# Cross-attention prologue reordered to project text before audio, with first-batch bias, squares, norm and hi/lo work redistributed over the engines, and the Pool residual adds grouped in the batch step

A Trainium2 kernel in raw Bass, reviewed for correctness before it was run.

## The reference

~~~python
import numpy as np
import jax
import jax.numpy as jnp
def _softmax(x, axis=-1):
    return jax.nn.softmax(x, axis=axis)
def _gelu(x):
    return jax.nn.gelu(x, approximate=True)
def _silu(x):
    return jax.nn.silu(x)
def _sigmoid(x):
    return jax.nn.sigmoid(x)
def _layernorm(x, axis=-1, eps=1e-05):
    m = jnp.mean(x, axis=axis, keepdims=True)
    v = jnp.var(x, axis=axis, keepdims=True)
    return (x - m) / jnp.sqrt(v + eps)
def _scatter_add(tgt, idx, src, axis=0):
    return tgt.at[idx].add(src)
def _segment_sum(src, seg, n):
    return jax.ops.segment_sum(src, seg, n)
kernel_name = 'mk_xattn_seq_d1_seqx_r2_b455df'
def setup_inputs(seed: int=0):
    np.random.seed(seed)
    _w = jnp.asarray
    def _rec_inputs():
        import jax
        import jax.numpy as jnp
        _rk = jax.random.key(seed)
        x = -0.0003929 + 0.9999 * jax.random.normal(jax.random.fold_in(_rk, 1), (16, 512, 512), jnp.float32)
        _lenS = 512 - jax.random.randint(jax.random.fold_in(_rk, 7), (16,), 0, max(1, 512 // 4) + 1, jnp.int32)
        _lenS2 = 512 - jax.random.randint(jax.random.fold_in(_rk, 8), (16,), 0, max(1, 512 // 4) + 1, jnp.int32)
        _ctx_768P = jax.random.normal(jax.random.fold_in(_rk, 11), (16, 16, 384), jnp.float32)
        _ctx_768c = jax.random.dirichlet(jax.random.fold_in(_rk, 511), 0.3 * jnp.ones((16,), jnp.float32), (16, 512))
        _ctx_768t = jnp.einsum('bsk,bkd->bsd', _ctx_768c, _ctx_768P)
        _ctx_768t = _ctx_768t * jax.lax.rsqrt(jnp.mean(jnp.square(_ctx_768t)) + 1e-12) * 0.953939
        ctx_768 = -5.15168e-05 + 0.999825 * (_ctx_768t + 0.3 * jax.random.normal(jax.random.fold_in(_rk, 611), (16, 512, 384), jnp.float32))
        return (x, ctx_768)
    x, ctx_768 = _rec_inputs()
    def _L0_xattn_setup():
        import jax, jax.numpy as jnp
        import numpy as np
        D_TEXT, D_AUDIO, D_HID = (512, 384, 512)
        EPS = 1e-05
        def layer_norm(x, gamma, beta):
            mu = jnp.mean(x, axis=-1, keepdims=True)
            var = jnp.mean(jnp.square(x - mu), axis=-1, keepdims=True)
            return (x - mu) * jax.lax.rsqrt(var + EPS) * gamma + beta
        key = jax.random.key(seed)
        ks = jax.random.split(key, 8)
        B, L, S = (16, 512, 1024)
        def xavier(k, shape):
            bound = np.sqrt(6.0 / (shape[0] + shape[1]))
            return jax.random.uniform(k, shape, jnp.float32, -bound, bound)
        return {'H_l': jax.random.normal(ks[0], (B, L, D_TEXT), jnp.float32), 'H_a': jax.random.normal(ks[1], (B, S, D_AUDIO), jnp.float32), 'W_text': xavier(ks[2], (D_TEXT, D_HID)), 'b_text': jnp.zeros((D_HID,), jnp.float32), 'W_audio': xavier(ks[3], (D_AUDIO, D_HID)), 'b_audio': jnp.zeros((D_HID,), jnp.float32), 'W_out': xavier(ks[4], (D_HID, D_HID)), 'b_out': jnp.zeros((D_HID,), jnp.float32), 'g1': jnp.ones((D_HID,), jnp.float32), 'beta1': jnp.zeros((D_HID,), jnp.float32), 'g2': jnp.ones((D_HID,), jnp.float32), 'beta2': jnp.zeros((D_HID,), jnp.float32), 'g_out': jnp.ones((D_HID,), jnp.float32), 'beta_out': jnp.zeros((D_HID,), jnp.float32)}
    _L0_xattn_all = _L0_xattn_setup()
    _L0_xattn_in = {k: v for k, v in _L0_xattn_all.items() if k in ('W_text', 'b_text', 'W_audio', 'b_audio', 'W_out', 'b_out', 'g1', 'beta1', 'g2', 'beta2', 'g_out', 'beta_out')}
    del _L0_xattn_all
    return {'x': x, 'ctx_768': ctx_768, 'L0_xattn_W_text': _L0_xattn_in['W_text'], 'L0_xattn_b_text': _L0_xattn_in['b_text'], 'L0_xattn_W_audio': _L0_xattn_in['W_audio'], 'L0_xattn_b_audio': _L0_xattn_in['b_audio'], 'L0_xattn_W_out': _L0_xattn_in['W_out'], 'L0_xattn_b_out': _L0_xattn_in['b_out'], 'L0_xattn_g1': _L0_xattn_in['g1'], 'L0_xattn_beta1': _L0_xattn_in['beta1'], 'L0_xattn_g2': _L0_xattn_in['g2'], 'L0_xattn_beta2': _L0_xattn_in['beta2'], 'L0_xattn_g_out': _L0_xattn_in['g_out'], 'L0_xattn_beta_out': _L0_xattn_in['beta_out']}
def reference(x, ctx_768, L0_xattn_W_text, L0_xattn_b_text, L0_xattn_W_audio, L0_xattn_b_audio, L0_xattn_W_out, L0_xattn_b_out, L0_xattn_g1, L0_xattn_beta1, L0_xattn_g2, L0_xattn_beta2, L0_xattn_g_out, L0_xattn_beta_out):
    import jax
    import jax.numpy as jnp
    def _L0_xattn_ref(H_l, H_a, W_text, b_text, W_audio, b_audio, W_out, b_out, g1, beta1, g2, beta2, g_out, beta_out):
        import jax, jax.numpy as jnp
        import numpy as np
        D_TEXT, D_AUDIO, D_HID = (512, 384, 512)
        EPS = 1e-05
        def layer_norm(x, gamma, beta):
            mu = jnp.mean(x, axis=-1, keepdims=True)
            var = jnp.mean(jnp.square(x - mu), axis=-1, keepdims=True)
            return (x - mu) * jax.lax.rsqrt(var + EPS) * gamma + beta
        text_p = jnp.einsum('bld,dh->blh', H_l, W_text) + b_text
        audio_p = jnp.einsum('bsd,dh->bsh', H_a, W_audio) + b_audio
        Q = layer_norm(text_p, g1, beta1)
        K = layer_norm(audio_p, g2, beta2)
        V = audio_p
        scale = 1.0 / np.sqrt(D_HID).astype(np.float32)
        scores = jnp.einsum('blh,bsh->bls', Q, K) * scale
        alpha = jax.nn.softmax(scores, axis=-1)
        H_hyper = jnp.einsum('bls,bsh->blh', alpha, V)
        H_hyper = jnp.einsum('blh,hk->blk', H_hyper, W_out) + b_out
        return layer_norm(H_hyper + H_l, g_out, beta_out)
    x = _L0_xattn_ref(x, ctx_768, L0_xattn_W_text, L0_xattn_b_text, L0_xattn_W_audio, L0_xattn_b_audio, L0_xattn_W_out, L0_xattn_b_out, L0_xattn_g1, L0_xattn_beta1, L0_xattn_g2, L0_xattn_beta2, L0_xattn_g_out, L0_xattn_beta_out)
    return x
_drawn_inputs = setup_inputs
def setup_inputs(seed=0):
    import zlib
    import numpy as np
    out = dict(_drawn_inputs(seed))
    spreads = {'L0_xattn_b_text': (0.0, 0.521),
     'L0_xattn_b_audio': (0.0, 0.1),
     'L0_xattn_b_out': (0.0, 0.1),
     'L0_xattn_g1': (1.0, 0.2),
     'L0_xattn_beta1': (0.0, 0.511),
     'L0_xattn_g2': (1.0, 0.2),
     'L0_xattn_beta2': (0.0, 0.8),
     'L0_xattn_g_out': (1.0, 0.2),
     'L0_xattn_beta_out': (0.0, 0.1)}
    factors = {}
    for name, (base, spread) in spreads.items():
        noise = np.random.default_rng([zlib.crc32(name.encode()), seed]).standard_normal(out[name].shape)
        drawn = base * np.exp(spread * noise) if base else spread * noise
        out[name] = jnp.asarray(drawn.astype(out[name].dtype))
    for name, factor in factors.items():
        out[name] = (out[name] * factor).astype(out[name].dtype)
    return out
~~~

## The kernel before

This version passed the check below.

Parts that the change does not touch are left out, as marked.

~~~python
import concourse.bass as bass
from concourse import mybir
from contextlib import ExitStack
def cross_attention(nc, x_rows, x_cols, ctx_rows, ctx_cols, w_text, b_text, b_text_col, w_audio, w_audio_t, b_audio, b_audio_col,
                    w_out, b_out, g1, beta1, g2, beta2, g_out, beta_out, out):
    f32 = mybir.dt.float32
    f32r = mybir.dt.float32r
    ALU = mybir.AluOpType
    ACT = mybir.ActivationFunctionType
    AX = mybir.AxisListType
    P = 128
    BATCHES, _, ROWS_H = x_rows.shape
    H = w_out.shape[1]
    D = w_audio.shape[0]
    T = ROWS_H // H
    L = T * P
    KH = H // P
    KD = D // P
    assert T == 4 and KH == 4 and L == 512
    SCALE = float(H) ** -0.5
    EPS = 1e-5
    DMA = 16
# ... lines 23 to 25 left out
    with ctx:
        def sb(name, shape, dt=f32):
            return ctx.enter_context(nc.sbuf_tensor(name, shape, dt))
        def sem(name):
            return ctx.enter_context(nc.semaphore(name))
# ... lines 31 to 42 left out
        MINUS_HALF, EPSILON, ZERO, ONE = range(4)
# ... lines 44 to 60 left out
        y_bn, y_mv = sb("y_bn", [P, T, 6]), sb("y_mv", [P, T, 2])
        y_var, y_rstd = sb("y_var", [P, T]), sb("y_rstd", [P, T])
        y_mr, y_bias = sb("y_mr", [P, T]), sb("y_bias", [P, T])
        bank = [ctx.enter_context(nc.psum_tensor(f"bank{i}", [P, 512], f32)) for i in range(8)]
        A, B = bank[0:4], bank[4:8]
        wt_in, wa_in = q_raw, k_raw[:, 0:KD, :]
        wo_in, waT_in = work[:, :, :], c_in[:, :, :]
        ba_cols = y[:, :, 0:P]
        ba_row, bt_row = squares[:, 0, :], squares[:, 1, :]
        first_squares = xT_in
        s_wt = [sem(f"wt_landed{c}") for c in range(KH)]
        s_wa = [sem(f"wa_landed{c}") for c in range(KD)]
        s_xT0 = [sem(f"xT_of_batch0_landed{c}") for c in range(KH)]
        s_cT0 = [sem(f"cT_of_batch0_landed{c}") for c in range(KD)]
        s_wo, s_waT = sem("wo_landed"), sem("waT_landed")
        s_brows, s_rows = sem("projection_bias_rows_landed"), sem("output_rows_landed")
        s_ones, s_same = sem("ones_made"), sem("same_of_32_made")
        s_cols = sem("cols_landed")
        s_const = sem("constants_made")
# ... lines 80 to 93 left out
        class Side:
            def __init__(self, name, inT, in_hi, in_lo, w_hi, w_lo, chunks, raw, hi, lo, bias, g, beta):
                self.inT, self.in_hi, self.in_lo, self.w_hi, self.w_lo = inT, in_hi, in_lo, w_hi, w_lo
                self.chunks, self.raw, self.hi, self.lo = chunks, raw, hi, lo
# ... lines 98 to 130 left out
        def _(sp):
# ... lines 132 to 136 left out
                             .rearrange("p (c l) -> p c l", c=KD)).then_inc(s_cTin, DMA)
            def load_c(b):
                sp.dma_start(c_in[:, :, :], ctx_rows[b, :, :]
                             .rearrange("p (t d) -> p t d", t=T)).then_inc(s_cin, DMA)
            def load_x(b, t):
                sp.dma_start(y[:, t, :], x_rows[b, :, t * H:(t + 1) * H]).then_inc(s_xin[t], DMA)
            def store(b, t):
                sp.dma_start(out[b, :, t * H:(t + 1) * H], y[:, t, :]).then_inc(s_stored[t], DMA)
            for inp, src, w, w_src, landed, w_landed, chunks in (
                    (cT_in, ctx_cols, wa_in, w_audio, s_cT0, s_wa, KD),
                    (xT_in, x_cols, wt_in, w_text, s_xT0, s_wt, KH)):
                for c in range(chunks):
                    sp.dma_start(w[:, c, :], w_src[c * P:(c + 1) * P, :]).then_inc(w_landed[c], DMA)
                    sp.dma_start(inp[:, c, :], src[0, :, c * L:(c + 1) * L]).then_inc(landed[c], DMA)
            sp.wait_ge(s_cTlo, KD)
            load_cT(1)
            sp.wait_ge(text.fold_made, 2)
            load_xT(1)
            sp.wait_ge(s_wvmm, KD)
            load_c(0)
            sp.wait_ge(s_resmm, 1)
            for t in range(T):
                load_x(0, t)
            def step(b, next2=True):
                if next2:
                    sp.wait_ge(s_xTlo, done(b + 1, KH, KH - 1))
                    load_xT(b + 2)
                    sp.wait_ge(s_cTlo, done(b + 1, KD, KD - 1))
                    load_cT(b + 2)
                sp.wait_ge(s_clo, done(b, T, T - 1))
                load_c(b + 1)
                for t in range(T + 1):
                    if t < T:
                        sp.wait_ge(s_yout, done(b, T, t))
                        store(b, t)
                    if t:
                        sp.wait_ge(s_stored[t - 1], DMA * (b + 1))
                        load_x(b + 1, t - 1)
            def last_stores(b):
                for t in (1, 2, 3, 0):
                    if t:
                        sp.wait_ge(s_yout_last, t)
                    else:
                        sp.wait_ge(s_yout, done(b, T, 0))
                    store(b, t)
            step(0)
# ... lines 183 to 186 left out
            for t in range(T):
                sp.wait_ge(s_stored[t], DMA * BATCHES)
        @block.tensor
        def _(pe):
            def product(psum, pairs, chunks, before_chunk=lambda k: None, after_chunk=lambda k: None):
                for k in range(chunks):
                    before_chunk(k)
# ... lines 194 to 199 left out
            def halves(t, left_hi, left_lo, right_hi, right_lo):
# ... lines 201 to 203 left out
                return [(lh, rh), (lh, rl), (ll, rh)]
            def tile_product(t, left_hi, left_lo, right_hi, right_lo, chunks, psum, before_chunk=lambda k: None):
                return product(psum, halves(t, left_hi, left_lo, right_hi, right_lo), chunks, before_chunk)
            def project_as_cut(side, banks, in_hi_made, in_lo_made, w_hi_made, w_lo_made):
                for k in range(side.chunks):
                    for n in range(3):
# ... lines 210 to 215 left out
                        for c in range(KH):
# ... lines 217 to 219 left out
                            if k == side.chunks - 1 and n == 2:
                                last.then_inc(side.product_made, 1)
            def project(side, c, after_chunk=lambda k: None):
                product(B[c][:, :], halves(c, side.w_hi, side.w_lo, side.in_hi, side.in_lo), side.chunks,
# ... lines 224 to 236 left out
            def sum_partitions(side, b, bank, last_reader):
                pe.wait_ge(*last_reader)
                pe.wait_ge(side.fold_made, done(b, 2, 1))
                nc.tensor.matmul(bank[:, 0:L // 32], same_of_32[:, :], side.folded[:, :], start=True,
                                 stop=True).then_inc(side.summed, 1)
            def spread(side, b, bank):
                pe.wait_ge(side.diag_made, done(b, 2, 1))
                for diag in (diag_hi, diag_lo):
                    last = nc.tensor.matmul(bank[:, :], ones[:, :], diag[:, :, :].rearrange("p t i -> p (t i)"),
                                            start=(diag is diag_hi), stop=(diag is diag_lo))
                last.then_inc(side.spread, 1)
            def set_up_product(k, left, psum, ready):
                last = nc.tensor.matmul(psum, left, wo_in[:, k, :], start=(k == 0), stop=(k == KH - 1))
                if k == KH - 1:
                    last.then_inc(ready, 1)
            def first_scores():
                pe.wait_ge(s_res, 1)
                for k in range(KH):
                    pe.wait_ge(audio.lo_made, k + 1)
                    pe.wait_ge(text.lo_made, k + 1)
                    for t in range(T):
                        for n, (l, r) in enumerate(halves(t, qT_hi, qT_lo, kT_hi, kT_lo)):
# ... lines 259 to 262 left out
            def scores(b, after_tile=lambda t: None):
                pe.wait_ge(text.lo_made, done(b, KH, 0))
                def chunk(k):
                    pe.wait_ge(audio.lo_made, done(b, KH, k))
                    if k:
                        pe.wait_ge(text.lo_made, done(b, KH, k))
                for t in range(T):
                    tile_product(t, qT_hi, qT_lo, kT_hi, kT_lo, KH, A[t][:, :],
# ... lines 271 to 280 left out
            def probs_t_of_tile(b, t):
                pe.wait_ge(s_y, done(b - 1, T, T - 1))
                pe.wait_ge(s_exp, done(b, T, t))
                for j in range(T):
                    last = transpose_probs(b, t, j, B[j])
                    if t == T - 1:
                        last.then_inc(s_ptr, 1)
            def probs_ctx(b, i, by_tile=False, after_chunk=lambda k: None):
                pe.wait_ge(s_clo, done(b, T, T - 1))
                def chunk(j):
# ... lines 291 to 295 left out
                product(A[i][:, :], [(ch, ph), (cl, ph), (ch, pl)], T, chunk, after_chunk).then_inc(s_pcmm, 1)
            def output(b, tiles, next1=True):
                def chunk(k):
                    pe.wait_ge(s_pclo, done(b, KD, k))
                for t in tiles:
                    if next1:
                        pe.wait_ge(text.biased, done(b + 1, KH, t))
                    else:
                        pe.wait_ge(s_plo, done(b, T, T - 1))
                    tile_product(t, pcT_hi, pcT_lo, wv_hi, wv_lo, KD, B[t][:, :],
                                 chunk if t == 0 else lambda k: None).then_inc(s_omm, 1)
            project_as_cut(audio, B, s_cThi, s_cTlo, s_wahi, s_walo)
            project_as_cut(text, A, s_xThi, s_xTlo, s_wthi, s_wtlo)
            pe.wait_ge(s_waT, DMA)
            pe.wait_ge(s_wo, DMA)
            for i in range(KD):
                pe.wait_ge(audio.biased, i + 1)
                for k in range(KH):
                    set_up_product(k, waT_in[:, k, i * P:(i + 1) * P], B[i][:, :], s_wvmm)
                    if (i, k) == (1, 1):
                        sum_partitions(text, 0, A[3], (text.biased, KH))
                    elif (i, k) == (1, 3):
                        sum_partitions(audio, 0, B[3], (audio.biased, KH))
                    elif (i, k) == (2, 1):
                        pe.wait_ge(s_ones, 1)
                        spread(text, 0, A[3])
            spread(audio, 0, B[3])
            pe.wait_ge(s_bacols, 1)
            for k in range(KH):
                set_up_product(k, ba_cols[:, k, 0:P], A[0][:, :], s_resmm)
            pe.wait_ge(s_const, 5)
            def step(b, first=False):
                if first:
                    first_scores()
                else:
                    scores(b)
# ... lines 332 to 356 left out
        def _(act):
            def cut_xT(b, chunks):
                if 0 in chunks:
                    act.wait_ge(s_xTin, DMA * b)
                for c in chunks:
                    nc.scalar.activation(xT_hi[:, c, :], xT_in[:, c, :], ACT.Copy).then_inc(s_xThi, 1)
            def cut_cT(b):
                act.wait_ge(s_cTin, DMA * b)
                for c in range(KD):
                    nc.scalar.activation(cT_hi[:, c, :], cT_in[:, c, :], ACT.Copy).then_inc(s_cThi, 1)
            def first_hi(side, w, w_hi, w_col, landed, hi_made, w_hi_made):
                for c in range(side.chunks):
                    act.wait_ge(landed[c], DMA)
                    nc.scalar.activation(side.in_hi[:, c, :], side.inT[:, c, :], ACT.Copy).then_inc(hi_made, 1)
                    act.wait_ge(s_wmean, 2 * (w_col + c) + 2)
                    nc.scalar.activation(w_hi[:, c, :], w[:, c, :], ACT.Identity,
                                         bias=w_mean[:, w_col + c:w_col + c + 1]).then_inc(w_hi_made, 1)
            def cut_c(b):
                act.wait_ge(s_cin, DMA * (b + 1))
                for t in range(T):
                    nc.scalar.activation(c_hi[:, t, :], c_in[:, t, :], ACT.Copy).then_inc(s_chi, 1)
            def first_audio_bias(c):
                act.wait_ge(audio.product_made, c + 1)
                nc.scalar.activation(k_raw[:, c, :], B[c][:, :], ACT.Identity,
                                     bias=bias_cols[:, audio.bias, c:c + 1]).then_inc(audio.biased, 1)
            def square(side, b, chunks, squares=squares):
                if side is text and 0 in chunks and squares is not first_squares:
                    act.wait_ge(audio.fold_made, done(b, 2, 1))
                for c in chunks:
                    act.wait_ge(side.biased, done(b, KH, c))
                    nc.scalar.activation(squares[:, c, :], side.raw[:, c, :], ACT.Square).then_inc(side.squared, 1)
            def variance(side, b, bank):
                act.wait_ge(side.summed, done(b, 1, 0))
                for g in range(4):
                    group = slice(32 * g, 32 * g + 32)
                    nc.scalar.activation(side.var[group, :],
                                         bank[group, 0:L // 32].rearrange("p (t g) -> p g t", g=4)[:, g, :],
                                         ACT.Identity, scale=1.0 / H,
                                         bias=consts[group, EPSILON, 0:1]).then_inc(side.var_made, 1)
            def cut_rstd(side, b):
                act.wait_ge(side.rstd_made, done(b, 1, 0))
                nc.scalar.activation(side.rstd_hi[:, :], side.rstd[:, :], ACT.Copy).then_inc(side.rstd_hi_made, 1)
            def affine_chunk(side, b, c):
                act.wait_ge(side.normed, done(b, KH, c))
                nc.scalar.activation(side.raw[:, c, :], side.raw[:, c, :], ACT.Identity,
                                     scale=cols[:, side.g, c:c + 1],
                                     bias=cols[:, side.beta, c:c + 1]).then_inc(side.affine, 1)
            def cut_chunk(side, b, c):
                act.wait_ge(side.affine, done(b, KH, c))
                nc.scalar.activation(side.hi[:, c, :], side.raw[:, c, :], ACT.Copy).then_inc(side.hi_made, 1)
            def affine(side, b, chunks=range(KH + 1)):
                for c in chunks:
                    if c < KH:
                        affine_chunk(side, b, c)
                    if c:
                        cut_chunk(side, b, c - 1)
            def exps(b, tiles):
                for t in tiles:
                    act.wait_ge(s_sbias, done(b, T, t))
                    nc.scalar.activation(work[:, t, :], A[t][:, :], ACT.Exp, scale=SCALE,
                                         bias=s_bias[:, t:t + 1],
                                         accum_out=p_sum[:, t:t + 1]).then_inc(s_exp, 1)
            def probs_hi(b, banks):
                for j in range(T):
                    act.wait_ge(s_ptr, done(b, T, j))
                    nc.scalar.activation(pT_hi[:, j, :], banks[j][:, :], ACT.Copy).then_inc(s_phi, 1)
            def probs_ctx_hi(b, i):
                act.wait_ge(s_pcmm, done(b, KD, i))
                nc.scalar.activation(pcT_hi[:, i, :], A[i][:, :], ACT.Copy).then_inc(s_pchi, 1)
            def norm_y(b, tiles=range(T), by_tile=False):
                for t in tiles:
                    if by_tile or t == 0:
                        act.wait_ge(s_ybias, done(b, 1, t))
                    nc.scalar.activation(y[:, t, :], y[:, t, :], ACT.Identity, scale=y_rstd[:, t:t + 1],
                                         bias=y_bias[:, t:t + 1]).then_inc(s_yn, 1)
            first_hi(audio, wa_in, wa_hi, 0, s_cT0, s_cThi, s_wahi)
            first_hi(text, wt_in, wt_hi, KD, s_xT0, s_xThi, s_wthi)
            act.wait_ge(s_walo, KD)
            act.wait_ge(s_bcent, 2)
            first_audio_bias(0)
            for c in range(1, KH):
                first_audio_bias(c)
                square(audio, 0, (c - 1,))
            square(audio, 0, (KH - 1,))
            act.wait_ge(s_xTlo, KH)
            square(text, 0, range(KH), first_squares)
            act.wait_ge(s_const, 4)
            variance(text, 0, A[3])
            cut_rstd(text, 0)
            variance(audio, 0, B[3])
            cut_rstd(audio, 0)
            for c in range(3):
                affine_chunk(text, 0, c)
                cut_chunk(text, 0, c)
            affine_chunk(audio, 0, 0)
            affine_chunk(text, 0, 3)
            affine_chunk(audio, 0, 1)
            cut_chunk(text, 0, 3)
            affine_chunk(audio, 0, 2)
            affine_chunk(audio, 0, 3)
            for i in range(KD):
                act.wait_ge(s_wvmm, i + 1)
                nc.scalar.activation(wv_hi[:, i, :], B[i][:, :], ACT.Copy).then_inc(s_wvhi, 1)
            cut_xT(1, range(KH))
            def step(b, first=False, next1=True, next2=True):
                if next1:
                    if not first:
                        act.wait_ge(s_omm, done(b - 1, T, T - 1))
                    cut_cT(b + 1)
                if not next1:
# ... lines 467 to 505 left out
        def _(dve):
            def f(ap):
                return ap.bitcast(f32)
            def row_mean(row, col, landed, landed_at):
# ... lines 510 to 512 left out
                nc.vector.tensor_scalar(w_mean[:, col:col + 1], w_mean[:, col:col + 1], -1.0 / H, None,
                                        ALU.mult).then_inc(s_wmean, 1)
            def first_lo(side, w, w_col, w_landed, hi_made, lo_made, w_hi_made, w_lo_made):
                for c in range(side.chunks):
                    col = w_col + c
                    row_mean(w[:, c, :], col, w_landed[c], DMA)
                    dve.wait_ge(hi_made, c + 1)
                    nc.vector.tensor_tensor(side.in_lo[:, c, :], side.inT[:, c, :], f(side.in_hi[:, c, :]),
                                            ALU.subtract).then_inc(lo_made, 1)
                    dve.wait_ge(w_hi_made, c + 1)
                    nc.vector.scalar_tensor_tensor(out=side.w_lo[:, c, :], in0=w[:, c, :],
                                                   scalar=w_mean[:, col:col + 1],
                                                   in1=f(side.w_hi[:, c, :]), op0=ALU.add,
                                                   op1=ALU.subtract).then_inc(w_lo_made, 1)
            def centre_bias(side, row, column, col):
                row_mean(row, col, s_brows, 2 * DMA)
                dve.wait_ge(s_wmean, 2 * col + 2)
                nc.vector.tensor_scalar(bias_cols[:, side.bias, :], cols[:, column, :], w_mean[:, col:col + 1], None,
                                        ALU.add).then_inc(s_bcent, 1)
            def cut_xT(b, chunks):
                for c in chunks:
                    dve.wait_ge(s_xThi, done(b, KH, c))
                    nc.vector.tensor_tensor(xT_lo[:, c, :], xT_in[:, c, :], f(xT_hi[:, c, :]),
                                            ALU.subtract).then_inc(s_xTlo, 1)
            def cut_cT(b):
                for c in range(KD):
                    dve.wait_ge(s_cThi, done(b, KD, c))
                    nc.vector.tensor_tensor(cT_lo[:, c, :], cT_in[:, c, :], f(cT_hi[:, c, :]),
                                            ALU.subtract).then_inc(s_cTlo, 1)
            def cut_c(b, t):
                dve.wait_ge(s_chi, done(b, T, t))
                nc.vector.tensor_tensor(c_lo[:, t, :], c_in[:, t, :], f(c_hi[:, t, :]),
                                        ALU.subtract).then_inc(s_clo, 1)
            def add_bias(side, b, chunks, banks=B):
                for c in chunks:
                    dve.wait_ge(side.product_made, done(b, KH, c))
                    nc.vector.tensor_scalar(side.raw[:, c, :], banks[c][:, :],
                                            bias_cols[:, side.bias, c:c + 1], None,
                                            ALU.add).then_inc(side.biased, 1)
            def add_first_squares():
                for c in range(1, KH):
                    dve.wait_ge(text.squared, c + 1)
                    if c > 1:
                        dve.wait_ge(text.added, c - 1)
                    nc.vector.tensor_tensor(first_squares[:, 0, :], first_squares[:, 0, :], first_squares[:, c, :],
                                            ALU.add).then_inc(text.added, 1)
            def first_key_hi(c):
                dve.wait_ge(audio.affine, c + 1)
                nc.vector.tensor_copy(kT_hi[:, c, :], k_raw[:, c, :]).then_inc(audio.hi_made, 1)
            def fold(side, b, squares=squares):
                u32 = mybir.dt.uint32
                dve.wait_ge(side.added, done(b, KH - 1, KH - 2))
                nc.vector.transpose(squares[:, 1, :].bitcast(u32), squares[:, 0, :].bitcast(u32)).then_inc(side.fold_made, 1)
                dve.wait_ge(side.fold_made, done(b, 2, 0))
                nc.vector.reduce_sum(side.folded[:, :], squares[:, 1, :].rearrange("p (n i) -> p n i", i=32),
                                     AX.X).then_inc(side.fold_made, 1)
            def diagonals(side, b):
                for diag, column, made in ((diag_hi, side.rstd, side.rstd_made), (diag_lo, side.rstd_lo, side.rstd_lo_made)):
                    dve.wait_ge(made, done(b, 1, 0))
                    nc.vector.tensor_tensor(diag[:, :, :],
                                            ident[:, :].rearrange("p (o i) -> p o i", o=1).broadcast_to([P, T, P]),
                                            column[:, :].rearrange("p (t o) -> p t o", o=1).broadcast_to([P, T, P]),
                                            ALU.mult).then_inc(side.diag_made, 1)
            def norm(side, b, c, bank=A[3]):
                if c == 0:
                    dve.wait_ge(side.spread, done(b, 1, 0))
                nc.vector.tensor_tensor(side.raw[:, c, :], side.raw[:, c, :], bank[:, :],
                                        ALU.mult).then_inc(side.normed, 1)
            def cut(side, b, c):
                dve.wait_ge(side.hi_made, done(b, KH, c))
                nc.vector.tensor_tensor(side.lo[:, c, :], side.raw[:, c, :], f(side.hi[:, c, :]),
                                        ALU.subtract).then_inc(side.lo_made, 1)
            def score_max(b, t):
                dve.wait_ge(s_smm, done(b, T, t))
# ... lines 587 to 590 left out
            def inverse_sums(b):
                dve.wait_ge(s_exp, done(b, T, T - 1))
                nc.vector.reciprocal(p_inv[:, :], p_sum[:, :]).then_inc(s_pinv, 1)
            def probs_lo(b, banks):
                for j in range(T):
                    dve.wait_ge(s_phi, done(b, T, j))
                    nc.vector.tensor_tensor(pT_lo[:, j, :], banks[j][:, :], f(pT_hi[:, j, :]),
                                            ALU.subtract).then_inc(s_plo, 1)
            def probs_ctx_lo(b, i):
                dve.wait_ge(s_pchi, done(b, KD, i))
                nc.vector.tensor_tensor(pcT_lo[:, i, :], A[i][:, :], f(pcT_hi[:, i, :]),
                                        ALU.subtract).then_inc(s_pclo, 1)
            def scale_and_shift(b, t):
                dve.wait_ge(s_yn, done(b, T, t))
                nc.vector.tensor_tensor(y[:, t, :], y[:, t, :], go_row[:, :], ALU.mult).then_inc(s_yg_last, 1)
                dve.wait_ge(s_yg_last, t)
                nc.vector.tensor_tensor(y[:, t, :], y[:, t, :], be_row[:, :], ALU.add).then_inc(s_yout_last, 1)
            def output_rows(b, t):
                if t == 0:
# ... lines 610 to 612 left out
                nc.vector.scalar_tensor_tensor(out=y[:, t, :], in0=B[t][:, :], scalar=p_inv[:, t:t + 1],
                                               in1=y[:, t, :], op0=ALU.mult, op1=ALU.add).then_inc(s_y, 1)
                dve.wait_ge(s_y, done(b, T, t))
                nc.vector.bn_stats(y_bn[:, t, :], y[:, t, :]).then_inc(s_ybn, 1)
                dve.wait_ge(s_walo, 1)
                dve.wait_ge(s_ybn, done(b, T, t))
                nc.vector.bn_aggr(y_mv[:, t, :], y_bn[:, t, :]).then_inc(s_ymv, 1)
            dve.wait_ge(s_const, 4)
            nc.vector.tensor_copy(ones[:, :], consts[:, ONE, 0:1].broadcast_to([P, P])).then_inc(s_ones, 1)
            dve.wait_ge(s_const, 5)
            same = same_of_32[:, :].rearrange("p (g i) -> p g i", i=32)
            nc.vector.reduce_sum(same[:, 0, :], ident[:, :].rearrange("p (g i) -> p i g", i=32),
                                 AX.X).then_inc(s_same, 1)
            dve.wait_ge(s_same, 1)
            nc.vector.tensor_copy(same[:, 1:4, :], same[:, 0:1, :].broadcast_to([P, 3, 32])).then_inc(s_same, 1)
            dve.wait_ge(s_same, 2)
            first_lo(audio, wa_in, 0, s_wa, s_cThi, s_cTlo, s_wahi, s_walo)
            first_lo(text, wt_in, KD, s_wt, s_xThi, s_xTlo, s_wthi, s_wtlo)
            dve.wait_ge(s_cols, 6 * DMA)
            centre_bias(audio, ba_row, BA, KD + KH)
            centre_bias(text, bt_row, BT, KD + KH + 1)
            nc.vector.tensor_copy(ba_cols, cols[:, BA, :].rearrange("p (c o) -> p c o", o=1)
                                  .broadcast_to([P, KH, P])).then_inc(s_bacols, 1)
            dve.wait_ge(s_bcent, 2)
            dve.wait_ge(s_wtlo, KH)
            add_bias(text, 0, range(KH), A)
            add_first_squares()
            fold(text, 0, first_squares)
            fold(audio, 0)
            diagonals(text, 0)
            norm(text, 0, 0)
            diagonals(audio, 0)
            for c in range(1, KH):
                norm(text, 0, c)
            cut(text, 0, 0)
            norm(audio, 0, 0, B[3])
            norm(audio, 0, 1, B[3])
            first_key_hi(0)
            dve.wait_ge(s_rows, 3 * DMA)
            dve.wait_ge(s_resmm, 1)
            nc.vector.tensor_tensor(res_row[:, :], A[0][:, :], res_row[:, :], ALU.add).then_inc(s_res, 1)
            cut(text, 0, 1)
            norm(audio, 0, 2, B[3])
            first_key_hi(1)
            norm(audio, 0, 3, B[3])
            cut(text, 0, 2)
            first_key_hi(2)
            first_key_hi(3)
            cut(text, 0, 3)
            for i in range(KD):
                dve.wait_ge(s_wvhi, i + 1)
                nc.vector.tensor_tensor(wv_lo[:, i, :], B[i][:, :], f(wv_hi[:, i, :]),
                                        ALU.subtract).then_inc(s_wvlo, 1)
            cut_xT(1, range(KH))
            def step(b, first=False, next1=True):
                if first:
                    cut_cT(b + 1)
                score_max(b, 0)
# ... lines 671 to 732 left out
        def _(pool):
            nc.gpsimd.memset(ident[:, :], 0.0).then_inc(s_ident0, 1)
            for const, value in ((MINUS_HALF, -0.5), (EPSILON, EPS), (ZERO, 0.0), (ONE, 1.0)):
                nc.gpsimd.memset(consts[:, const, :], value).then_inc(s_const, 1)
            pool.wait_ge(s_ident0, 1)
            nc.gpsimd.affine_select(out=ident[:, :], in_=ident[:, :], compare_op=ALU.not_equal, fill=1.0,
                                    base=0, pattern=[[-1, P]], channel_multiplier=1).then_inc(s_const, 1)
            for row, v in ((ba_row, b_audio), (bt_row, b_text)):
                pool.dma_start(row, v.rearrange("(a h) -> a h", a=1).partition_broadcast(P)).then_inc(s_brows, DMA)
            for i, v in enumerate((g1, beta1, g2, beta2, b_audio_col, b_text_col)):
                pool.dma_start(cols[:, i, :], v).then_inc(s_cols, DMA)
            pool.dma_start(waT_in, w_audio_t.rearrange("(c p) d -> p c d", p=P)).then_inc(s_waT, DMA)
            pool.dma_start(wo_in, w_out.rearrange("(c p) h -> p c h", p=P)).then_inc(s_wo, DMA)
            for row, v in ((res_row, b_out), (go_row, g_out), (be_row, beta_out)):
                pool.dma_start(row[:, :], v.rearrange("(a h) -> a h", a=1).partition_broadcast(P)).then_inc(s_rows, DMA)
            def add_squares(side, b):
                for c in range(1, KH):
                    pool.wait_ge(side.squared, done(b, KH, c))
                    if c > 1:
                        pool.wait_ge(side.added, done(b, KH - 1, c - 2))
                    nc.gpsimd.tensor_tensor(squares[:, 0, :], squares[:, 0, :], squares[:, c, :],
                                            ALU.add).then_inc(side.added, 1)
            def inverse_deviation(side, b):
                pool.wait_ge(side.var_made, done(b, 4, 3))
                nc.gpsimd.tensor_tensor(side.rstd[:, :], side.var[:, :], consts[:, MINUS_HALF, :],
                                        ALU.pow).then_inc(side.rstd_made, 1)
                pool.wait_ge(side.rstd_hi_made, done(b, 1, 0))
                nc.gpsimd.tensor_tensor(side.rstd_lo[:, :], side.rstd[:, :], side.rstd_hi[:, :].bitcast(f32),
                                        ALU.subtract).then_inc(side.rstd_lo_made, 1)
            def add_residual(b, tiles):
                for t in tiles:
                    pool.wait_ge(s_xin[t], DMA * (b + 1))
                    nc.gpsimd.tensor_tensor(y[:, t, :], y[:, t, :], res_row[:, :], ALU.add).then_inc(s_xres, 1)
            def norms(b, n, t):
                nc.gpsimd.tensor_tensor(y_var[:, t], y_mv[:, t, 1], consts[:, EPSILON, t], ALU.add).then_inc(s_yvar, 1)
                pool.wait_ge(s_yvar, done(b, 1, n))
                nc.gpsimd.tensor_tensor(y_rstd[:, t], y_var[:, t], consts[:, MINUS_HALF, t],
                                        ALU.pow).then_inc(s_yrs, 1)
                pool.wait_ge(s_yrs, done(b, 1, n))
                nc.gpsimd.tensor_tensor(y_mr[:, t], y_mv[:, t, 0], y_rstd[:, t], ALU.mult).then_inc(s_ymr, 1)
                pool.wait_ge(s_ymr, done(b, 1, n))
                nc.gpsimd.tensor_tensor(y_bias[:, t], consts[:, ZERO, t], y_mr[:, t],
                                        ALU.subtract).then_inc(s_ybias, 1)
            def scale_and_shift(b, t):
                pool.wait_ge(s_yn, done(b, T, t))
                nc.gpsimd.tensor_tensor(y[:, t, :], y[:, t, :], go_row[:, :], ALU.mult).then_inc(s_yg, 1)
                pool.wait_ge(s_yg, done(b, T, t))
                nc.gpsimd.tensor_tensor(y[:, t, :], y[:, t, :], be_row[:, :], ALU.add).then_inc(s_yout, 1)
            def finish(b):
                pool.wait_ge(s_ymv, done(b, T, T - 1))
                norms(b, 0, slice(0, T))
                for t in range(T):
                    scale_and_shift(b, t)
            def finish_last(b):
                for t in range(T):
                    pool.wait_ge(s_ymv, done(b, T, t))
                    norms(b, t, slice(t, t + 1))
                scale_and_shift(b, 0)
            pool.wait_ge(s_const, 5)
            add_squares(audio, 0)
            inverse_deviation(text, 0)
            inverse_deviation(audio, 0)
            for c in range(KH):
                pool.wait_ge(audio.hi_made, c + 1)
                nc.gpsimd.tensor_tensor(kT_lo[:, c, :], k_raw[:, c, :], kT_hi[:, c, :].bitcast(f32),
                                        ALU.subtract).then_inc(audio.lo_made, 1)
            pool.wait_ge(s_res, 1)
            def step(b, first=False, next1=True):
                if not first:
                    finish(b - 1)
                if next1:
                    add_squares(audio, b + 1)
                    inverse_deviation(audio, b + 1)
                add_residual(b, (0,))
                if next1:
                    add_squares(text, b + 1)
                    inverse_deviation(text, b + 1)
                add_residual(b, (1, 2, 3))
            step(0, first=True)
            with pool.Fori(1, BATCHES - 1) as b:
                step(b)
            step(BATCHES - 1, next1=False)
            finish_last(BATCHES - 1)
def kernel(**inputs):
    import numpy as _np
    import concourse.bacc as _bacc
    from concourse import mybir as _mybir
    from concourse.bass_utils import run_bass_kernel_spmd as _run
    P = 128
# ... lines 822 to 842 left out
    for name, a in given.items():
        a = _np.ascontiguousarray(a)
        arrays[f"in_{name}"] = a
        aps[name] = nc.dram_tensor(f"in_{name}", a.shape, _mybir.dt.from_np(a.dtype), kind="ExternalInput").ap()
    n, r, d = x.shape
    aps["out"] = nc.dram_tensor("out_rows", (n, P, (r // P) * d), _mybir.dt.float32, kind="ExternalOutput").ap()
# ... lines 849 to 852 left out
~~~

## The change

The change makes batch 0 project the text side first into banks B and the audio side second into banks A. Text squares and their adds on Pool can then proceed while the audio low halves are still being cut. ScalarE adds the first biases and makes the squares for both sides through one helper. The audio squares borrow `xT_in`, the query low halves go to Pool and the key low halves to VectorE. In the batch step Pool now finishes both deviations before adding the residual to all four tiles.

~~~diff
--- before.py
+++ after.py
@@ -66,9 +66,9 @@
         wt_in, wa_in = q_raw, k_raw[:, 0:KD, :]
         wo_in, waT_in = work[:, :, :], c_in[:, :, :]
         ba_cols = y[:, :, 0:P]
         ba_row, bt_row = squares[:, 0, :], squares[:, 1, :]
-        first_squares = xT_in
+        audio_squares0 = xT_in
         s_wt = [sem(f"wt_landed{c}") for c in range(KH)]
         s_wa = [sem(f"wa_landed{c}") for c in range(KD)]
         s_xT0 = [sem(f"xT_of_batch0_landed{c}") for c in range(KH)]
         s_cT0 = [sem(f"cT_of_batch0_landed{c}") for c in range(KD)]
@@ -142,16 +142,16 @@
                 sp.dma_start(y[:, t, :], x_rows[b, :, t * H:(t + 1) * H]).then_inc(s_xin[t], DMA)
             def store(b, t):
                 sp.dma_start(out[b, :, t * H:(t + 1) * H], y[:, t, :]).then_inc(s_stored[t], DMA)
             for inp, src, w, w_src, landed, w_landed, chunks in (
-                    (cT_in, ctx_cols, wa_in, w_audio, s_cT0, s_wa, KD),
-                    (xT_in, x_cols, wt_in, w_text, s_xT0, s_wt, KH)):
+                    (xT_in, x_cols, wt_in, w_text, s_xT0, s_wt, KH),
+                    (cT_in, ctx_cols, wa_in, w_audio, s_cT0, s_wa, KD)):
                 for c in range(chunks):
                     sp.dma_start(w[:, c, :], w_src[c * P:(c + 1) * P, :]).then_inc(w_landed[c], DMA)
                     sp.dma_start(inp[:, c, :], src[0, :, c * L:(c + 1) * L]).then_inc(landed[c], DMA)
             sp.wait_ge(s_cTlo, KD)
             load_cT(1)
-            sp.wait_ge(text.fold_made, 2)
+            sp.wait_ge(audio.fold_made, 2)
             load_xT(1)
             sp.wait_ge(s_wvmm, KD)
             load_c(0)
             sp.wait_ge(s_resmm, 1)
@@ -303,24 +303,24 @@
                     else:
                         pe.wait_ge(s_plo, done(b, T, T - 1))
                     tile_product(t, pcT_hi, pcT_lo, wv_hi, wv_lo, KD, B[t][:, :],
                                  chunk if t == 0 else lambda k: None).then_inc(s_omm, 1)
-            project_as_cut(audio, B, s_cThi, s_cTlo, s_wahi, s_walo)
-            project_as_cut(text, A, s_xThi, s_xTlo, s_wthi, s_wtlo)
+            project_as_cut(text, B, s_xThi, s_xTlo, s_wthi, s_wtlo)
+            project_as_cut(audio, A, s_cThi, s_cTlo, s_wahi, s_walo)
             pe.wait_ge(s_waT, DMA)
             pe.wait_ge(s_wo, DMA)
+            sum_partitions(text, 0, B[3], (text.biased, KH))
             for i in range(KD):
-                pe.wait_ge(audio.biased, i + 1)
+                pe.wait_ge(text.biased, i + 1)
                 for k in range(KH):
                     set_up_product(k, waT_in[:, k, i * P:(i + 1) * P], B[i][:, :], s_wvmm)
-                    if (i, k) == (1, 1):
-                        sum_partitions(text, 0, A[3], (text.biased, KH))
+                    if (i, k) == (1, 0):
+                        pe.wait_ge(s_ones, 1)
+                        spread(text, 0, B[3])
                     elif (i, k) == (1, 3):
-                        sum_partitions(audio, 0, B[3], (audio.biased, KH))
-                    elif (i, k) == (2, 1):
-                        pe.wait_ge(s_ones, 1)
-                        spread(text, 0, A[3])
-            spread(audio, 0, B[3])
+                        sum_partitions(audio, 0, A[3], (audio.biased, KH))
+                    elif (i, k) == (2, 3):
+                        spread(audio, 0, A[3])
             pe.wait_ge(s_bacols, 1)
             for k in range(KH):
                 set_up_product(k, ba_cols[:, k, 0:P], A[0][:, :], s_resmm)
             pe.wait_ge(s_const, 5)
@@ -374,14 +374,18 @@
             def cut_c(b):
                 act.wait_ge(s_cin, DMA * (b + 1))
                 for t in range(T):
                     nc.scalar.activation(c_hi[:, t, :], c_in[:, t, :], ACT.Copy).then_inc(s_chi, 1)
-            def first_audio_bias(c):
-                act.wait_ge(audio.product_made, c + 1)
-                nc.scalar.activation(k_raw[:, c, :], B[c][:, :], ACT.Identity,
-                                     bias=bias_cols[:, audio.bias, c:c + 1]).then_inc(audio.biased, 1)
-            def square(side, b, chunks, squares=squares):
-                if side is text and 0 in chunks and squares is not first_squares:
+            def first_bias_and_squares(side, banks, squares):
+                for c in range(KH + 1):
+                    if c < KH:
+                        act.wait_ge(side.product_made, c + 1)
+                        nc.scalar.activation(side.raw[:, c, :], banks[c][:, :], ACT.Identity,
+                                             bias=bias_cols[:, side.bias, c:c + 1]).then_inc(side.biased, 1)
+                    if c:
+                        square(side, 0, (c - 1,), squares, first=True)
+            def square(side, b, chunks, squares=squares, first=False):
+                if side is text and 0 in chunks and not first:
                     act.wait_ge(audio.fold_made, done(b, 2, 1))
                 for c in chunks:
                     act.wait_ge(side.biased, done(b, KH, c))
                     nc.scalar.activation(squares[:, c, :], side.raw[:, c, :], ACT.Square).then_inc(side.squared, 1)
@@ -428,33 +432,27 @@
                     if by_tile or t == 0:
                         act.wait_ge(s_ybias, done(b, 1, t))
                     nc.scalar.activation(y[:, t, :], y[:, t, :], ACT.Identity, scale=y_rstd[:, t:t + 1],
                                          bias=y_bias[:, t:t + 1]).then_inc(s_yn, 1)
-            first_hi(audio, wa_in, wa_hi, 0, s_cT0, s_cThi, s_wahi)
-            first_hi(text, wt_in, wt_hi, KD, s_xT0, s_xThi, s_wthi)
+            first_hi(text, wt_in, wt_hi, 0, s_xT0, s_xThi, s_wthi)
+            first_hi(audio, wa_in, wa_hi, KH + 2, s_cT0, s_cThi, s_wahi)
+            act.wait_ge(s_wtlo, KH)
+            act.wait_ge(s_bcent, 2)
+            first_bias_and_squares(text, B, squares)
             act.wait_ge(s_walo, KD)
-            act.wait_ge(s_bcent, 2)
-            first_audio_bias(0)
-            for c in range(1, KH):
-                first_audio_bias(c)
-                square(audio, 0, (c - 1,))
-            square(audio, 0, (KH - 1,))
             act.wait_ge(s_xTlo, KH)
-            square(text, 0, range(KH), first_squares)
             act.wait_ge(s_const, 4)
-            variance(text, 0, A[3])
+            variance(text, 0, B[3])
+            first_bias_and_squares(audio, A, audio_squares0)
             cut_rstd(text, 0)
-            variance(audio, 0, B[3])
-            cut_rstd(audio, 0)
-            for c in range(3):
+            for c in range(KH):
                 affine_chunk(text, 0, c)
+                if c == 1:
+                    variance(audio, 0, A[3])
+                if c == 2:
+                    cut_rstd(audio, 0)
                 cut_chunk(text, 0, c)
-            affine_chunk(audio, 0, 0)
-            affine_chunk(text, 0, 3)
-            affine_chunk(audio, 0, 1)
-            cut_chunk(text, 0, 3)
-            affine_chunk(audio, 0, 2)
-            affine_chunk(audio, 0, 3)
+            affine(audio, 0)
             for i in range(KD):
                 act.wait_ge(s_wvmm, i + 1)
                 nc.scalar.activation(wv_hi[:, i, :], B[i][:, :], ACT.Copy).then_inc(s_wvhi, 1)
             cut_xT(1, range(KH))
@@ -548,18 +546,15 @@
                     dve.wait_ge(side.product_made, done(b, KH, c))
                     nc.vector.tensor_scalar(side.raw[:, c, :], banks[c][:, :],
                                             bias_cols[:, side.bias, c:c + 1], None,
                                             ALU.add).then_inc(side.biased, 1)
-            def add_first_squares():
+            def add_audio_squares0():
                 for c in range(1, KH):
-                    dve.wait_ge(text.squared, c + 1)
+                    dve.wait_ge(audio.squared, c + 1)
                     if c > 1:
-                        dve.wait_ge(text.added, c - 1)
-                    nc.vector.tensor_tensor(first_squares[:, 0, :], first_squares[:, 0, :], first_squares[:, c, :],
-                                            ALU.add).then_inc(text.added, 1)
-            def first_key_hi(c):
-                dve.wait_ge(audio.affine, c + 1)
-                nc.vector.tensor_copy(kT_hi[:, c, :], k_raw[:, c, :]).then_inc(audio.hi_made, 1)
+                        dve.wait_ge(audio.added, c - 1)
+                    nc.vector.tensor_tensor(audio_squares0[:, 0, :], audio_squares0[:, 0, :], audio_squares0[:, c, :],
+                                            ALU.add).then_inc(audio.added, 1)
             def fold(side, b, squares=squares):
                 u32 = mybir.dt.uint32
                 dve.wait_ge(side.added, done(b, KH - 1, KH - 2))
                 nc.vector.transpose(squares[:, 1, :].bitcast(u32), squares[:, 0, :].bitcast(u32)).then_inc(side.fold_made, 1)
@@ -625,41 +620,33 @@
                                  AX.X).then_inc(s_same, 1)
             dve.wait_ge(s_same, 1)
             nc.vector.tensor_copy(same[:, 1:4, :], same[:, 0:1, :].broadcast_to([P, 3, 32])).then_inc(s_same, 1)
             dve.wait_ge(s_same, 2)
-            first_lo(audio, wa_in, 0, s_wa, s_cThi, s_cTlo, s_wahi, s_walo)
-            first_lo(text, wt_in, KD, s_wt, s_xThi, s_xTlo, s_wthi, s_wtlo)
+            first_lo(text, wt_in, 0, s_wt, s_xThi, s_xTlo, s_wthi, s_wtlo)
             dve.wait_ge(s_cols, 6 * DMA)
-            centre_bias(audio, ba_row, BA, KD + KH)
-            centre_bias(text, bt_row, BT, KD + KH + 1)
+            centre_bias(text, bt_row, BT, KH)
+            centre_bias(audio, ba_row, BA, KH + 1)
             nc.vector.tensor_copy(ba_cols, cols[:, BA, :].rearrange("p (c o) -> p c o", o=1)
                                   .broadcast_to([P, KH, P])).then_inc(s_bacols, 1)
-            dve.wait_ge(s_bcent, 2)
-            dve.wait_ge(s_wtlo, KH)
-            add_bias(text, 0, range(KH), A)
-            add_first_squares()
-            fold(text, 0, first_squares)
-            fold(audio, 0)
+            first_lo(audio, wa_in, KH + 2, s_wa, s_cThi, s_cTlo, s_wahi, s_walo)
+            fold(text, 0)
             diagonals(text, 0)
-            norm(text, 0, 0)
+            for c in range(KH):
+                norm(text, 0, c, B[3])
+            add_audio_squares0()
+            fold(audio, 0, audio_squares0)
             diagonals(audio, 0)
-            for c in range(1, KH):
-                norm(text, 0, c)
-            cut(text, 0, 0)
-            norm(audio, 0, 0, B[3])
-            norm(audio, 0, 1, B[3])
-            first_key_hi(0)
+            norm(audio, 0, 0)
+            norm(audio, 0, 1)
+            cut(audio, 0, 0)
+            norm(audio, 0, 2)
+            cut(audio, 0, 1)
+            norm(audio, 0, 3)
             dve.wait_ge(s_rows, 3 * DMA)
             dve.wait_ge(s_resmm, 1)
             nc.vector.tensor_tensor(res_row[:, :], A[0][:, :], res_row[:, :], ALU.add).then_inc(s_res, 1)
-            cut(text, 0, 1)
-            norm(audio, 0, 2, B[3])
-            first_key_hi(1)
-            norm(audio, 0, 3, B[3])
-            cut(text, 0, 2)
-            first_key_hi(2)
-            first_key_hi(3)
-            cut(text, 0, 3)
+            cut(audio, 0, 2)
+            cut(audio, 0, 3)
             for i in range(KD):
                 dve.wait_ge(s_wvhi, i + 1)
                 nc.vector.tensor_tensor(wv_lo[:, i, :], B[i][:, :], f(wv_hi[:, i, :]),
                                         ALU.subtract).then_inc(s_wvlo, 1)
@@ -758,10 +745,10 @@
                                         ALU.pow).then_inc(side.rstd_made, 1)
                 pool.wait_ge(side.rstd_hi_made, done(b, 1, 0))
                 nc.gpsimd.tensor_tensor(side.rstd_lo[:, :], side.rstd[:, :], side.rstd_hi[:, :].bitcast(f32),
                                         ALU.subtract).then_inc(side.rstd_lo_made, 1)
-            def add_residual(b, tiles):
-                for t in tiles:
+            def add_residual(b):
+                for t in range(T):
                     pool.wait_ge(s_xin[t], DMA * (b + 1))
                     nc.gpsimd.tensor_tensor(y[:, t, :], y[:, t, :], res_row[:, :], ALU.add).then_inc(s_xres, 1)
             def norms(b, n, t):
                 nc.gpsimd.tensor_tensor(y_var[:, t], y_mv[:, t, 1], consts[:, EPSILON, t], ALU.add).then_inc(s_yvar, 1)
@@ -788,27 +775,26 @@
                     pool.wait_ge(s_ymv, done(b, T, t))
                     norms(b, t, slice(t, t + 1))
                 scale_and_shift(b, 0)
             pool.wait_ge(s_const, 5)
-            add_squares(audio, 0)
+            add_squares(text, 0)
             inverse_deviation(text, 0)
-            inverse_deviation(audio, 0)
             for c in range(KH):
-                pool.wait_ge(audio.hi_made, c + 1)
-                nc.gpsimd.tensor_tensor(kT_lo[:, c, :], k_raw[:, c, :], kT_hi[:, c, :].bitcast(f32),
-                                        ALU.subtract).then_inc(audio.lo_made, 1)
+                if c == 2:
+                    inverse_deviation(audio, 0)
+                pool.wait_ge(text.hi_made, c + 1)
+                nc.gpsimd.tensor_tensor(qT_lo[:, c, :], q_raw[:, c, :], qT_hi[:, c, :].bitcast(f32),
+                                        ALU.subtract).then_inc(text.lo_made, 1)
             pool.wait_ge(s_res, 1)
             def step(b, first=False, next1=True):
                 if not first:
                     finish(b - 1)
                 if next1:
                     add_squares(audio, b + 1)
                     inverse_deviation(audio, b + 1)
-                add_residual(b, (0,))
-                if next1:
                     add_squares(text, b + 1)
                     inverse_deviation(text, b + 1)
-                add_residual(b, (1, 2, 3))
+                add_residual(b)
             step(0, first=True)
             with pool.Fori(1, BATCHES - 1) as b:
                 step(b)
             step(BATCHES - 1, next1=False)
~~~

## The check

The check is the build for the chip, then a run in the instruction-level simulator with its race detector on. The run must end, and the outputs must be finite and agree with the reference within bounds. The ways it can end:

A. it passes
B. a data race: two accesses to the same memory (SBUF, PSUM or DRAM) that nothing orders, a PSUM bank conflict among them
C. a semaphore race: a wait that different increments can meet, or an increment or clear that is not ordered with a wait and can change what the wait sees
D. deadlock or hang: instructions wait on each other for ever, whether the build finds the cycle, the simulator stops, or the run times out
E. NaN or inf turns up in an output or on the way
F. wrong values: finite, but they differ from the reference by more than the check allows
G. a read of memory that was never written or still holds another tile's data, or an access out of bounds
H. the build refuses the kernel: no space, an operand or instruction that the hardware rules do not allow, or a check of the builder such as low-precision accumulation
I. the chip stops the program with an error

## The review, before the run

**`s_wmean` counting.** The waits `2 * (w_col + c) + 2` and `2 * col + 2` need columns in execution order. VectorE now runs text 0–3, `centre_bias` 4 and 5, then audio 6–8. The largest column is 8, as before. Safe.

**Aliases.**
- `q_raw` is `wt_in`: ScalarE waits `s_wtlo, KH` before the text bias. Safe.
- `k_raw` is `wa_in`: it waits `s_walo, KD` before the audio bias. Safe.
- `squares[:, 0:2]` holds the bias rows: `act.wait_ge(s_bcent, 2)` follows both row means. Safe.
- `audio_squares0` is `xT_in`: ScalarE waits `s_xTlo, KH` before writing. SP reloads only after `audio.fold_made, 2`, which follows the last reduce. Safe.

**PSUM.**
- B[0..2]: the wv products wait `text.biased, i + 1`.
- B[3]: text sum waits `text.biased, KH`. Spread waits `diag_made`, which follows `var_made` 4, so the variance reads are finished.
- A[3]: audio sum waits `audio.biased, KH`; spread follows the audio variance the same way.
- A[0]: the residual product follows the same `audio.biased, KH` wait.
- `first_scores` overwrites A[3] after `s_res`. VectorE issues `norm(audio, 0, 3)` before that increment, so program order covers it, as it covered the text norms before.
- B[3] is last read by the text norms. They precede the `s_res` increment that `first_scores` waits for and the wv cuts.

**Diagonals.** `diag_hi` and `diag_lo` are shared. `diagonals(audio, 0)` follows `norm(text, 0, 0, B[3])`, which waits for the text spread, so the matmul has read them. Safe.

**Prologue cycles.**
- ScalarE: text bias, text variance, audio bias, `cut_rstd(text)`. The variance needs PE past both projections and VectorE's `fold(text)`. `first_hi(audio)` and `first_lo(audio)` already precede those.
- Pool runs `inverse_deviation(audio)` at c == 2, after `text.hi_made` 2. ScalarE produces hi 2 before `cut_rstd(audio)` at its c == 2, and audio variance precedes that. No cycle.
- VectorE `cut(audio, 0, 0)` needs audio affines 0 and 1, and norms 0 and 1 are already issued. The later cuts follow the same pattern.

**Mixed incrementers.**
- `text.lo_made` gets 4 from Pool in batch 0. VectorE's later cuts follow `score_max`, which depends on `first_scores` having waited for all 4.
- `audio.added` gets 3 from VectorE. Pool's next ones follow `pool.wait_ge(s_res, 1)`.
- `biased` from ScalarE is ordered before VectorE's batch-1 increments through `squared` and `added`.

**Buffer reuse into batch 1.** Pool reads `q_raw` for `qT_lo`. VectorE's batch-1 text bias follows the score wait. Batch-1 audio squares in `squares` follow `fold(text, 0)` through VectorE's order and `audio.biased`.

**Numerics.** Same formulas. Key high halves come from the `cut_chunk` helper instead of a VectorE copy. Nothing new is read before it is written.

**Least trusted place: Pool's step.** `add_residual(b)` for tile 0 used to come before `add_squares(text, b + 1)`. It now follows `inverse_deviation(text, b + 1)`. That needs `text.fold_made` from VectorE, then PE's sum and ScalarE's variance.

If VectorE runs `output_rows(b, 0)`, presumably gated by `s_xres`, before `fold(text, b + 1)`, the engines deadlock in `step(0)`. The VectorE step is not shown.

Tiles 1–3 already had this dependency and passed. Folding first is also the natural order, since the text deviation is the critical path. The new order then can only delay output tile 0. SP adds no cycle: the inputs of batch b + 1 are loaded ahead of the stores involved.

Chances: A 0.71, B 0.06, C 0.03, D 0.14, E 0.01, F 0.02, G 0.01, H 0.02, I 0.00.

Forecast: A

## The result

The version passed the check.

## An earlier try

An earlier version of this change deadlocked:

~~~text
DeadlockException: Deadlock detected!
simulate(): machine quiescent with 31 timeline(s) still parked — deadlock:
  core 0 I-1160: parked on SemWait { wait: SyncWait { sync_type: semaphore, id: 123, ant_name: Some("weight_means"), wait_mode: sem_ge_imm, wait_value: Some(10), wait_reg: None }, receive_overhead_ns: 8 }
  core 0 I-1162: parked on DeviceAcquire { device: Engine { engine: Activation, component: WAIT_STAGE }, role: OTHER, parts: DeviceParts { mask: 65535, mode: 0 } }
  core 0 I-1164: parked on DeviceAcquire { device: Engine { engine: Activation, component: WAIT_STAGE }, role: OTHER, parts: DeviceParts { mask: 65535, mode: 0 } }
  core 0 I-1166: parked on DeviceAcquire { device: Engine { engine: Activation, component: WAIT_STAGE }, role: OTHER, parts: DeviceParts { mask: 65535, mode: 0 } }
  core 0 I-1168: parked on DeviceAcquire { device: Engine { engine: Activation, component: WAIT_STAGE }, role: OTHER, parts: DeviceParts { mask: 65535, mode: 0 } }
  core 0 I-1171: parked on DeviceAcquire { device: Engine { engine: Activation, component: WAIT_STAGE }, role: OTHER, parts: DeviceParts { mask: 65535, mode: 0 } }
[cut]
~~~

From that version to this one:

~~~diff
--- before.py
+++ after.py
@@ -428,19 +428,19 @@
                 act.wait_ge(s_pcmm, done(b, KD, i))
                 nc.scalar.activation(pcT_hi[:, i, :], A[i][:, :], ACT.Copy).then_inc(s_pchi, 1)
             def norm_y(b, tiles=range(T), by_tile=False):
                 for t in tiles:
                     if by_tile or t == 0:
                         act.wait_ge(s_ybias, done(b, 1, t))
                     nc.scalar.activation(y[:, t, :], y[:, t, :], ACT.Identity, scale=y_rstd[:, t:t + 1],
                                          bias=y_bias[:, t:t + 1]).then_inc(s_yn, 1)
             first_hi(text, wt_in, wt_hi, 0, s_xT0, s_xThi, s_wthi)
-            first_hi(audio, wa_in, wa_hi, KH, s_cT0, s_cThi, s_wahi)
+            first_hi(audio, wa_in, wa_hi, KH + 2, s_cT0, s_cThi, s_wahi)
             act.wait_ge(s_wtlo, KH)
             act.wait_ge(s_bcent, 2)
             first_bias_and_squares(text, B, squares)
             act.wait_ge(s_walo, KD)
             act.wait_ge(s_xTlo, KH)
             act.wait_ge(s_const, 4)
             variance(text, 0, B[3])
             first_bias_and_squares(audio, A, audio_squares0)
             cut_rstd(text, 0)
@@ -617,23 +617,23 @@
             dve.wait_ge(s_const, 5)
             same = same_of_32[:, :].rearrange("p (g i) -> p g i", i=32)
             nc.vector.reduce_sum(same[:, 0, :], ident[:, :].rearrange("p (g i) -> p i g", i=32),
                                  AX.X).then_inc(s_same, 1)
             dve.wait_ge(s_same, 1)
             nc.vector.tensor_copy(same[:, 1:4, :], same[:, 0:1, :].broadcast_to([P, 3, 32])).then_inc(s_same, 1)
             dve.wait_ge(s_same, 2)
             first_lo(text, wt_in, 0, s_wt, s_xThi, s_xTlo, s_wthi, s_wtlo)
             dve.wait_ge(s_cols, 6 * DMA)
-            centre_bias(text, bt_row, BT, KD + KH)
-            centre_bias(audio, ba_row, BA, KD + KH + 1)
+            centre_bias(text, bt_row, BT, KH)
+            centre_bias(audio, ba_row, BA, KH + 1)
             nc.vector.tensor_copy(ba_cols, cols[:, BA, :].rearrange("p (c o) -> p c o", o=1)
                                   .broadcast_to([P, KH, P])).then_inc(s_bacols, 1)
-            first_lo(audio, wa_in, KH, s_wa, s_cThi, s_cTlo, s_wahi, s_walo)
+            first_lo(audio, wa_in, KH + 2, s_wa, s_cThi, s_cTlo, s_wahi, s_walo)
             fold(text, 0)
             diagonals(text, 0)
             for c in range(KH):
                 norm(text, 0, c, B[3])
             add_audio_squares0()
             fold(audio, 0, audio_squares0)
             diagonals(audio, 0)
             norm(audio, 0, 0)
             norm(audio, 0, 1)
~~~

## Which parts matter

Each of these was run through the same check:

- the change without its part at lines 153 to 322 (from `sp.wait_ge(text.fold_made, 2)`) of the kernel before: deadlocked ("DeadlockException: Deadlock detected! / simulate(): machine quiescent with 56 timeline(s) still parked — deadlock: /   core 0 I-1191: parked on SemWait { wait: SyncWait { sync_type: semaphore, id: 170, ant_name: Some("text_summed"), wait_mode: sem_ge_imm, wait_value: Some(1), wait_reg: None }, receive_overhead_ns: 8 }")

## Why

**Row-mean columns.** `s_wmean` is a running count, so a wait for `2 * (w_col + c) + 2` is right only if columns are numbered in VectorE's execution order. VectorE runs `first_lo(text, wt_in, 0, ...)`, then `centre_bias(text, bt_row, BT, KH)` and `centre_bias(audio, ba_row, BA, KH + 1)`, then `first_lo(audio, wa_in, KH + 2, ...)`. That gives columns 0–3, 4, 5 and 6–8.

The earlier try kept this order but numbered the biases `KD + KH` (7) and 8, and audio from `KH` (4). ScalarE, past `first_hi(text, ...)`, stood in `first_hi(audio, ...)` waiting for 2·4+2 = 10, the value in the log. VectorE, past `first_lo(text, ...)`, still had `centre_bias(text, ...)` ahead of `first_lo(audio, ...)`. Text supplies 8 increments, and with column 7 the `2 * col + 2` in `centre_bias` asks for 16.

ScalarE stayed parked, so the count stayed below 10, and the second increment of that row mean never landed. The start of `row_mean` is left out, so VectorE's exact stopping instruction is an inference. The diff to the passing version changes only these column numbers.

**PE order against ScalarE.** ScalarE runs `variance(text, 0, B[3])` before `first_bias_and_squares(audio, A, audio_squares0)`. So `text.summed` must not sit behind any wait on `audio.biased`. The new PE code puts `sum_partitions(text, 0, B[3], (text.biased, KH))` ahead of the loop, and the loop waits `text.biased, i + 1`.

The run without lines 153 to 322 shows the opposite. There PE still reached `pe.wait_ge(audio.biased, i + 1)` at i = 0 before its text sum at `(1, 1)`. ScalarE stood in the text variance, before any audio bias. ScalarE waited for `text_summed` 1, as printed, and PE waited for an audio bias that comes later on ScalarE.

**Interleavings around the audio deviation and cuts.**
- Pool calls `inverse_deviation(audio, 0)` at `c == 2`, needing only two text high halves first. ScalarE makes those before `cut_rstd(audio, 0)`. At `c == 3`, Pool would wait for a third high half, which ScalarE makes after `cut_rstd(audio, 0)`, itself waiting on Pool (not run).
- `affine(audio, 0)` issues affine 1 before cut 0, so VectorE must issue `norm(audio, 0, 1)` before `cut(audio, 0, 0)`, and it does. Swapping them would deadlock (not run).

**Bank A[3].** The audio norms now read A[3], which `first_scores` overwrites after `pe.wait_ge(s_res, 1)`. VectorE makes `s_res` after `norm(audio, 0, 3)`. In the version before, the `res_row` add stood between audio norms, which was safe because they read B[3]. Leaving it there would let scores overwrite A[3] under the last norms (not run).

**`xT_in` as audio scratch.** ScalarE waits `s_xTlo, KH` before writing squares. SP reloads after `sp.wait_ge(audio.fold_made, 2)`. The old `text.fold_made` would allow the reload while audio squares are in use. The left-out run did contain that old line but deadlocked, so it does not test it.

**Pool's step.** `add_residual(b)` now follows `inverse_deviation(text, b + 1)`. The pass shows no cycle there. Most of VectorE's step is left out, so the line that prevents one cannot be quoted.

The evidence does not isolate the `xT_in` wait, the A[3] order or the Pool placement, and it says nothing of speed.

## On a chip

By the Trainium skill's ScalarE page, chip activations are table fits (its measured `exp` is off by up to 165 ULP). By its PSUM page, two engines on one bank and quadrant at once raise an error; the code's semaphores separate them in the places traced, but no chip run is shown.

## The review in hindsight

The forecast was right. The deciding step was the `s_wmean` paragraph: it listed columns 0–3, 4, 5 and 6–8 and said the waits "need columns in execution order". That is exactly the difference from the try that deadlocked.

One gap is real. Under prologue cycles it says the text variance "needs PE past both projections and VectorE's `fold(text)`" and adds just that `first_hi(audio)` and `first_lo(audio)` precede those. It did not ask whether PE meets a wait on `audio.biased` before the text sum, although ScalarE makes audio biases only after that variance. The lines `sum_partitions(text, 0, B[3], (text.biased, KH))` and `pe.wait_ge(text.biased, i + 1)` close it, and the run with the old PE part deadlocks there. The review cited the second line only for bank safety.

It gave its least trust to Pool's step, a fair choice since most of VectorE's step is left out. It noted that tiles 1–3 already had the dependency, which narrowed the risk to tile 0. The shown failures both lay in the prologue instead.

## What to carry to other kernels

When work is reordered around a counting semaphore, recompute each threshold from the producer's new order; an index that served as both storage column and count must be renumbered with it or split in two. When one engine's sequence is swapped, walk its partner's sequence too: each wait must be met by increments that the partner issues without first needing something later in the waiter. Both failing runs here were such mismatches between waits and increments, and the buffers and formulas were not what stopped them.
